# Start-up of the cross-attention stage: load order on the sync queue, placement of the latent weight split, and the order of the mask and score matmuls in the first slot

A Trainium2 kernel in raw Bass, reviewed for correctness before it was run.

## The reference

~~~python
import numpy as np
import jax
import jax.numpy as jnp
def _softmax(x, axis=-1):
    return jax.nn.softmax(x, axis=axis)
def _gelu(x):
    return jax.nn.gelu(x, approximate=True)
def _silu(x):
    return jax.nn.silu(x)
def _sigmoid(x):
    return jax.nn.sigmoid(x)
def _layernorm(x, axis=-1, eps=1e-05):
    m = jnp.mean(x, axis=axis, keepdims=True)
    v = jnp.var(x, axis=axis, keepdims=True)
    return (x - m) / jnp.sqrt(v + eps)
def _scatter_add(tgt, idx, src, axis=0):
    return tgt.at[idx].add(src)
def _segment_sum(src, seg, n):
    return jax.ops.segment_sum(src, seg, n)
kernel_name = 'mk_perceiver_d1_seqx_r4_199f71'
def setup_inputs(seed: int=0):
    np.random.seed(seed)
    _w = jnp.asarray
    def _rec_inputs():
        import jax
        import jax.numpy as jnp
        _rk = jax.random.key(seed)
        x = -0.000125 + 0.9999 * jax.random.normal(jax.random.fold_in(_rk, 1), (32, 64, 512), jnp.float32)
        _lenS = 64 - jax.random.randint(jax.random.fold_in(_rk, 7), (32,), 0, max(1, 64 // 4) + 1, jnp.int32)
        _lenS2 = 256 - jax.random.randint(jax.random.fold_in(_rk, 8), (32,), 0, max(1, 256 // 4) + 1, jnp.int32)
        _ctx_2048P = jax.random.normal(jax.random.fold_in(_rk, 11), (32, 16, 512), jnp.float32)
        _ctx_2048c = jax.random.dirichlet(jax.random.fold_in(_rk, 511), 0.3 * jnp.ones((16,), jnp.float32), (32, 256))
        _ctx_2048t = jnp.einsum('bsk,bkd->bsd', _ctx_2048c, _ctx_2048P)
        _ctx_2048t = _ctx_2048t * jax.lax.rsqrt(jnp.mean(jnp.square(_ctx_2048t)) + 1e-12) * 0.953939
        ctx_2048 = -0.000514642 + 1.00011 * (_ctx_2048t + 0.3 * jax.random.normal(jax.random.fold_in(_rk, 611), (32, 256, 512), jnp.float32))
        _validS = jnp.arange(64)[None, :] < _lenS[:, None]
        _validS2 = jnp.arange(256)[None, :] < _lenS2[:, None]
        _causal = jnp.tril(jnp.ones((64, 64), dtype=bool))
        mask_BxS2_bk0 = jnp.logical_not(jnp.broadcast_to(_validS2[:, :], (32, 256)))
        return (x, ctx_2048, mask_BxS2_bk0)
    x, ctx_2048, mask_BxS2_bk0 = _rec_inputs()
    def _L0_xattn_setup():
        import jax, jax.numpy as jnp
        import numpy as np
        key = jax.random.key(seed)
        k1, k2, k3 = jax.random.split(key, 3)
        B, S, D, M = (8, 512, 512, 128)
        hidden_states = jax.random.normal(k1, (B, S, D), dtype=jnp.float32)
        memory_tokens = jax.random.normal(k2, (B, M, D), dtype=jnp.float32)
        memory_mask = jax.random.randint(k3, (B, M), 0, 2).astype(jnp.bool_)
        return {'hidden_states': hidden_states, 'memory_tokens': memory_tokens, 'memory_mask': memory_mask}
    _L0_xattn_all = _L0_xattn_setup()
    _L0_xattn_in = {k: v for k, v in _L0_xattn_all.items() if k in ()}
    del _L0_xattn_all
    def _L0_attn_setup():
        import jax, jax.numpy as jnp
        import numpy as np
        import math
        B, S, HID = (1, 512, 512)
        H, QLR, KVLR = (16, 384, 128)
        NOPE, ROPE, VD = (128, 64, 128)
        QKD = NOPE + ROPE
        def rmsnorm(x, w, eps=1e-06):
            v = jnp.mean(x * x, axis=-1, keepdims=True)
            return w * (x * jax.lax.rsqrt(v + eps))
        def rope_tables(seq_len, dim):
            inv_freq = 1.0 / 10000.0 ** (jnp.arange(0, dim, 2, dtype=jnp.float32) / dim)
            t = jnp.arange(seq_len, dtype=jnp.float32)[:, None]
            freqs = t * inv_freq[None, :]
            freqs = jnp.concatenate([freqs, freqs], axis=-1)
            return (jnp.cos(freqs), jnp.sin(freqs))
        def rotate_half(x):
            x1, x2 = jnp.split(x, 2, axis=-1)
            return jnp.concatenate([-x2, x1], axis=-1)
        key = jax.random.key(seed)
        ks = jax.random.split(key, 8)
        s = 0.02
        return {'x': jax.random.normal(ks[0], (B, S, HID), jnp.float32), 'wq_a_w': jax.random.normal(ks[1], (QLR, HID), jnp.float32) * s, 'wq_a_b': jnp.zeros((QLR,), jnp.float32), 'q_norm_w': jnp.ones((QLR,), jnp.float32), 'wq_b_w': jax.random.normal(ks[2], (H * QKD, QLR), jnp.float32) * s, 'wq_b_b': jnp.zeros((H * QKD,), jnp.float32), 'wkv_a_w': jax.random.normal(ks[3], (KVLR + ROPE, HID), jnp.float32) * s, 'wkv_a_b': jnp.zeros((KVLR + ROPE,), jnp.float32), 'kv_norm_w': jnp.ones((KVLR,), jnp.float32), 'wkv_b_w': jax.random.normal(ks[4], (H * (NOPE + VD), KVLR), jnp.float32) * s, 'wo_w': jax.random.normal(ks[5], (HID, H * VD), jnp.float32) * s, 'wo_b': jnp.zeros((HID,), jnp.float32)}
    _L0_attn_all = _L0_attn_setup()
    _L0_attn_in = {k: v for k, v in _L0_attn_all.items() if k in ('wq_a_w', 'wq_a_b', 'q_norm_w', 'wq_b_w', 'wq_b_b', 'wkv_a_w', 'wkv_a_b', 'kv_norm_w', 'wkv_b_w', 'wo_w', 'wo_b')}
    del _L0_attn_all
    def _L0_ffn_setup():
        import jax, jax.numpy as jnp
        import numpy as np
        HID = 512
        INTER = 2048
        NEXP = 8
        TOPK = 2
        EPS = 1e-05
        def _mock_fused_moe(x, selected_experts, routing_weights, expert_weight):
            y = jnp.einsum('bsh,hd->bsd', x, expert_weight)
            scale = routing_weights.sum(axis=-1, keepdims=True)
            return y * scale
        key = jax.random.key(seed)
        ks = jax.random.split(key, 6)
        s = lambda fan_in: 1.0 / np.sqrt(fan_in)
        return {'hidden_states': jax.random.normal(ks[0], (4, 1024, HID), dtype=jnp.float32), 'gate_w': jax.random.uniform(ks[1], (HID, NEXP), jnp.float32, -s(HID), s(HID)), 'up_w': jax.random.uniform(ks[2], (HID, INTER), jnp.float32, -s(HID), s(HID)), 'down_w': jax.random.uniform(ks[3], (INTER, HID), jnp.float32, -s(INTER), s(INTER)), 'expert_weight': jax.random.normal(ks[4], (HID, HID), dtype=jnp.float32), 'ln_gamma': jnp.ones((HID,), jnp.float32), 'ln_beta': jnp.zeros((HID,), jnp.float32)}
    _L0_ffn_all = _L0_ffn_setup()
    _L0_ffn_in = {k: v for k, v in _L0_ffn_all.items() if k in ('gate_w', 'up_w', 'down_w', 'expert_weight', 'ln_gamma', 'ln_beta')}
    del _L0_ffn_all
    return {'x': x, 'ctx_2048': ctx_2048, 'mask_BxS2_bk0': mask_BxS2_bk0, 'L0_attn_wq_a_w': _L0_attn_in['wq_a_w'], 'L0_attn_wq_a_b': _L0_attn_in['wq_a_b'], 'L0_attn_q_norm_w': _L0_attn_in['q_norm_w'], 'L0_attn_wq_b_w': _L0_attn_in['wq_b_w'], 'L0_attn_wq_b_b': _L0_attn_in['wq_b_b'], 'L0_attn_wkv_a_w': _L0_attn_in['wkv_a_w'], 'L0_attn_wkv_a_b': _L0_attn_in['wkv_a_b'], 'L0_attn_kv_norm_w': _L0_attn_in['kv_norm_w'], 'L0_attn_wkv_b_w': _L0_attn_in['wkv_b_w'], 'L0_attn_wo_w': _L0_attn_in['wo_w'], 'L0_attn_wo_b': _L0_attn_in['wo_b'], 'L0_ffn_gate_w': _L0_ffn_in['gate_w'], 'L0_ffn_up_w': _L0_ffn_in['up_w'], 'L0_ffn_down_w': _L0_ffn_in['down_w'], 'L0_ffn_expert_weight': _L0_ffn_in['expert_weight'], 'L0_ffn_ln_gamma': _L0_ffn_in['ln_gamma'], 'L0_ffn_ln_beta': _L0_ffn_in['ln_beta']}
def reference(x, ctx_2048, mask_BxS2_bk0, L0_attn_wq_a_w, L0_attn_wq_a_b, L0_attn_q_norm_w, L0_attn_wq_b_w, L0_attn_wq_b_b, L0_attn_wkv_a_w, L0_attn_wkv_a_b, L0_attn_kv_norm_w, L0_attn_wkv_b_w, L0_attn_wo_w, L0_attn_wo_b, L0_ffn_gate_w, L0_ffn_up_w, L0_ffn_down_w, L0_ffn_expert_weight, L0_ffn_ln_gamma, L0_ffn_ln_beta):
    import jax
    import jax.numpy as jnp
    def _L0_xattn_ref(hidden_states, memory_tokens, memory_mask):
        import jax, jax.numpy as jnp
        import numpy as np
        B, S, D = hidden_states.shape
        scale = 1.0 / jnp.sqrt(jnp.asarray(D, hidden_states.dtype))
        scores = jnp.einsum('bsd,bmd->bsm', hidden_states, memory_tokens) * scale
        neg_inf = jnp.asarray(-1e+30, scores.dtype)
        scores = jnp.where(memory_mask[:, None, :], scores, neg_inf)
        attn = jax.nn.softmax(scores, axis=-1)
        readout = jnp.einsum('bsm,bmd->bsd', attn, memory_tokens)
        valid_b = jnp.any(memory_mask, axis=-1)
        out = jnp.where(valid_b[:, None, None], readout, jnp.zeros_like(readout))
        return out
    def _L0_attn_ref(x, wq_a_w, wq_a_b, q_norm_w, wq_b_w, wq_b_b, wkv_a_w, wkv_a_b, kv_norm_w, wkv_b_w, wo_w, wo_b):
        import jax, jax.numpy as jnp
        import numpy as np
        import math
        B, S, HID = (1, 512, 512)
        H, QLR, KVLR = (16, 384, 128)
        NOPE, ROPE, VD = (128, 64, 128)
        QKD = NOPE + ROPE
        def rmsnorm(x, w, eps=1e-06):
            v = jnp.mean(x * x, axis=-1, keepdims=True)
            return w * (x * jax.lax.rsqrt(v + eps))
        def rope_tables(seq_len, dim):
            inv_freq = 1.0 / 10000.0 ** (jnp.arange(0, dim, 2, dtype=jnp.float32) / dim)
            t = jnp.arange(seq_len, dtype=jnp.float32)[:, None]
            freqs = t * inv_freq[None, :]
            freqs = jnp.concatenate([freqs, freqs], axis=-1)
            return (jnp.cos(freqs), jnp.sin(freqs))
        def rotate_half(x):
            x1, x2 = jnp.split(x, 2, axis=-1)
            return jnp.concatenate([-x2, x1], axis=-1)
        bs, seq_len, _ = x.shape
        q = x @ wq_a_w.T + wq_a_b
        q = rmsnorm(q, q_norm_w)
        q = q @ wq_b_w.T + wq_b_b
        q = q.reshape(bs, seq_len, H, QKD)
        q_nope, q_pe = (q[..., :NOPE], q[..., NOPE:])
        kv_full = x @ wkv_a_w.T + wkv_a_b
        kv, k_pe = (kv_full[..., :KVLR], kv_full[..., KVLR:])
        cos, sin = rope_tables(seq_len, ROPE)
        cos4 = cos[None, :, None, :]
        sin4 = sin[None, :, None, :]
        q_pe = q_pe * cos4 + rotate_half(q_pe) * sin4
        k_pe = k_pe * cos[None] + rotate_half(k_pe) * sin[None]
        wkv_b = wkv_b_w.reshape(H, NOPE + VD, KVLR)
        q_nope = jnp.einsum('bshd,hdc->bshc', q_nope, wkv_b[:, :NOPE])
        kv = rmsnorm(kv, kv_norm_w)
        scores = (jnp.einsum('bshc,btc->bsht', q_nope, kv) + jnp.einsum('bshr,btr->bsht', q_pe, k_pe)) / math.sqrt(QKD)
        s_idx = jnp.arange(seq_len)
        mask = jnp.where(s_idx[None, :, None, None] >= s_idx[None, None, None, :], 0.0, -jnp.inf)
        scores = jax.nn.softmax(scores + mask, axis=-1)
        out = jnp.einsum('bsht,btc->bshc', scores, kv)
        out = jnp.einsum('bshc,hdc->bshd', out, wkv_b[:, NOPE:])
        out = out.reshape(bs, seq_len, H * VD)
        return out @ wo_w.T + wo_b
    def _L0_ffn_ref(hidden_states, gate_w, up_w, down_w, expert_weight, ln_gamma, ln_beta):
        import jax, jax.numpy as jnp
        import numpy as np
        HID = 512
        INTER = 2048
        NEXP = 8
        TOPK = 2
        EPS = 1e-05
        def _mock_fused_moe(x, selected_experts, routing_weights, expert_weight):
            y = jnp.einsum('bsh,hd->bsd', x, expert_weight)
            scale = routing_weights.sum(axis=-1, keepdims=True)
            return y * scale
        residuals = hidden_states
        logits = jnp.einsum('bsh,he->bse', hidden_states, gate_w)
        routing_weights, selected_experts = jax.lax.top_k(logits, TOPK)
        h = jnp.einsum('bsh,hi->bsi', residuals, up_w)
        h = jnp.square(jax.nn.relu(h))
        shared_out = jnp.einsum('bsi,ih->bsh', h, down_w)
        moe_out = _mock_fused_moe(hidden_states, selected_experts, routing_weights, expert_weight)
        y = shared_out + moe_out
        mu = y.mean(axis=-1, keepdims=True)
        var = jnp.mean(jnp.square(y - mu), axis=-1, keepdims=True)
        return (y - mu) * jax.lax.rsqrt(var + EPS) * ln_gamma + ln_beta
    x = x + _L0_xattn_ref(_layernorm(x, axis=-1), ctx_2048, mask_BxS2_bk0)
    x = x + _L0_attn_ref(_layernorm(x, axis=-1), L0_attn_wq_a_w, L0_attn_wq_a_b, L0_attn_q_norm_w, L0_attn_wq_b_w, L0_attn_wq_b_b, L0_attn_wkv_a_w, L0_attn_wkv_a_b, L0_attn_kv_norm_w, L0_attn_wkv_b_w, L0_attn_wo_w, L0_attn_wo_b)
    x = x + _L0_ffn_ref(_layernorm(x, axis=-1), L0_ffn_gate_w, L0_ffn_up_w, L0_ffn_down_w, L0_ffn_expert_weight, L0_ffn_ln_gamma, L0_ffn_ln_beta)
    return x
_drawn_inputs = setup_inputs
def setup_inputs(seed=0):
    import zlib
    import numpy as np
    out = dict(_drawn_inputs(seed))
    spreads = {'L0_attn_wq_a_b': (0.0, 2.0),
     'L0_attn_q_norm_w': (1.0, 0.6),
     'L0_attn_wq_b_b': (0.0, 2.0),
     'L0_attn_wkv_a_b': (0.0, 0.1),
     'L0_attn_kv_norm_w': (1.0, 0.6),
     'L0_attn_wo_b': (0.0, 0.1),
     'L0_ffn_ln_gamma': (1.0, 0.2),
     'L0_ffn_ln_beta': (0.0, 0.1)}
    factors = {'L0_attn_wq_a_w': 8.0, 'L0_attn_wq_b_w': 3.764, 'L0_ffn_up_w': 2.731}
    for name, (base, spread) in spreads.items():
        noise = np.random.default_rng([zlib.crc32(name.encode()), seed]).standard_normal(out[name].shape)
        drawn = base * np.exp(spread * noise) if base else spread * noise
        out[name] = jnp.asarray(drawn.astype(out[name].dtype))
    for name, factor in factors.items():
        out[name] = (out[name] * factor).astype(out[name].dtype)
    return out
~~~

## The kernel before

This version passed the check below.

Parts that the change does not touch are left out, as marked.

~~~python
from contextlib import ExitStack
import concourse.bass as bass
from concourse import mybir
F32 = mybir.dt.float32
F32R = mybir.dt.float32r
BF16 = mybir.dt.bfloat16
U8 = mybir.dt.uint8
U16 = mybir.dt.uint16
ALU = mybir.AluOpType
ACT = mybir.ActivationFunctionType
AX_X = mybir.AxisListType.X
P = 128
BATCH, SEQ, HID, CTX = 32, 64, 512, 256
TOK = BATCH * SEQ
PAIRS = TOK // P
KH = HID // P
HEADS, QLR, KVLR, NOPE, ROPE, VD = 16, 384, 128, 128, 64, 128
KQ = QLR // P
QKD = NOPE + ROPE
ZW = QLR + KVLR + ROPE
HP = HEADS // 2
VECTORS = HEADS + KQ
INTER, NEXP = 2048, 8
KI = INTER // P
BIG = 1e30
def mm3(nc, out, lhs, rhs, first=True, last=True):
    (lh, ll), (rh, rl) = lhs, rhs
    nc.tensor.matmul(out, lh, rl, start=first, stop=False)
    nc.tensor.matmul(out, ll, rh, start=False, stop=False)
    return nc.tensor.matmul(out, lh, rh, start=False, stop=last)
def bcast_rows(ap, rows=P):
    return ap.rearrange("(a d) -> a d", a=1).broadcast_to([rows, ap.shape[0]])
# ... lines 33 to 37 left out
BYTES = {F32: 4, F32R: 4, BF16: 2, U8: 1, U16: 2}
# ... lines 39 to 53 left out
WQ_COLS = HEADS * QKD
RAW_A, RAW_B = 2 * HEADS * P + KQ * WQ_COLS + 6 * HID, 10 * HID
OVER_X = 10
# ... lines 57 to 119 left out
class Banks:
    def __init__(self, nc, ctx):
        (self.turn0, self.free, self.score, self.prob, self.turn1, self.read, self.z0, self.z1) = (
            ctx.enter_context(nc.psum_tensor("b_" + n, [P, 512], F32))
            for n in "turn0 free score prob turn1 read z0 z1".split())
        self.ring = [self.turn0, self.free, self.score, self.prob]
def stage_x(nc, ctx, A, scratch, mem, banks, w):
    sb, pair = mem.rest, mem.rest.pair
    x_all = nc.alloc_sbuf_tensor_at("x_x_all", [P, PAIRS, HID], F32, offset=mem.x_tiles)
    RING = 4
    ctxT = mem.contexts("ctxT", [P, RING, KH, 2 * CTX])
    ctx_in = mem.contexts("ctx_in", [P, RING, KH, HID])
    ident = mem.ident
    w_hi = sb("w_hi", [P, KH, ZW], F32R)
    w_raw = nc.alloc_sbuf_tensor_at("x_w_raw", [P, KH, ZW], F32, offset=sb.at)
    w_lo = sb("w_lo", [P, KH, ZW], F32R)
    mask_u8 = sb("mask_u8", [BATCH, CTX], U8)
    picks = sb("picks", [P, PAIRS + CTX // P, P], U16)
    xn0 = sb("xn0", [P, HID])
    xnT0 = sb("xnT0", [P, KH, P])
    probs = sb("probs", [P, CTX])
    pT = sb("pT", [P, CTX // P, P])
    xn1 = sb("xn1", [P, HID])
    xnT1 = [pair("xnT1a", [P, KH, P]), pair("xnT1b", [P, KH, P])]
# ... lines 144 to 162 left out
    q_rstd = sb("q_rstd", [P, 2])
    b_turn0, b_turn1, b_score, b_prob, b_read = banks.turn0, banks.turn1, banks.score, banks.prob, banks.read
    b_z = [banks.z0, banks.z1]
    s = {n: ctx.enter_context(nc.semaphore("x_" + n)) for n in (
        "x_loaded0 x_loaded1 x_loaded2 x_loaded3 x_loaded4 x_loaded5 masks_loaded small_loaded w_loaded ctxT_first0 ctxT_first1 "
        "ctxT_loaded0 ctxT_loaded1 ctxT_loaded2 ctxT_loaded3 ctx_loaded0 ctx_loaded1 ctx_loaded2 ctx_loaded3 x1_first x1_rest "
        "z_stored0 z_stored1 pool_setup consts masks_built w_hi w_lo "
        "stats0 var0 eps0 rstd0 shift0 norm0 turned0 xT0 stats1 var1 eps1 rstd1 shift1 norm1 turned1 xT1_hi xT1_lo "
        "scored maxed exped inverted validated p_turned pT "
        "read x1_done z_made z_biased squared q_var q_rstd q_scaled z_parts z_kv z_rope").split()}
    x_t = A["x"].rearrange("(t b) s d -> t (b s) d", b=2)
    x1_t = scratch["x1"].rearrange("(t p) d -> t p d", p=P)
    z_t = scratch["z"].rearrange("(t p) d -> t p d", p=P)
    mask_rows = picks[:, PAIRS:].bitcast(BF16).rearrange("p a n -> p (a n)")
    XR = 6
    QUERIES_AT = (11, 12, 12, 13, 13, 13)
    ZH = ZW // 2
# ... lines 180 to 188 left out
        eng.dma_start(z_t[p], zbuf[:, par]).then_inc(s[f"z_stored{par}"], 16)
    def sync(sp):
        def load_x(p):
            if p >= XR:
                sp.wait_ge(s[f"x_loaded{p % XR}"], 16 * (p // XR))
            sp.dma_start(x_all[:, p], x_t[p]).then_inc(s[f"x_loaded{p % XR}"], 16)
        def load_ctxT(p):
            if p >= RING:
                sp.wait_ge(s["scored"], p - RING + 1)
            sp.dma_start(ctxT[:, p % RING], A["ctx_turned"][p]).then_inc(s[f"ctxT_loaded{p % RING}"], 16)
        def load_ctx(p):
            if p >= RING:
                sp.wait_ge(s["read"], p - RING + 1)
            sp.dma_start(ctx_in[:, p % RING], A["ctx_rows"][p]).then_inc(s[f"ctx_loaded{p % RING}"], 16)
        def store_z(p, par):
            write_z(sp, p, par)
        def store_x1(first, n, done):
            sp.wait_ge(s["x1_done"], first + n)
            sp.dma_start(x1_t[first:first + n].rearrange("t p d -> p t d"), x_all[:, first:first + n]).then_inc(s[done], 16)
        def slot(p, par):
            if has(p + 6):
                load_x(p + 6)
            if has(p + 4):
                load_ctxT(p + 4)
            if has(p + 3):
                load_ctx(p + 3)
            if p == 2:
                w.load_vectors(sp)
            if p == 10:
                w.load_keys(sp)
            for c in range(w.QUERY_LOADS):
                if p == QUERIES_AT[c]:
                    w.load_queries(sp, c)
            if p == PAIRS - 3:
                store_x1(0, OVER_X, "x1_first")
            if p == PAIRS - 2:
                w.load_values(sp)
            if p == PAIRS - 1:
                sp.wait_ge(s["x1_first"], 16)
                w.load_last(sp)
                store_x1(OVER_X, PAIRS - 1 - OVER_X, "x1_rest")
        def first_ctxT(h):
            sp.dma_start(ctxT[:, 0, 2 * h:2 * h + 2], A["ctx_turned"][0, :, 2 * h:2 * h + 2]).then_inc(s[f"ctxT_first{h}"], 16)
        load_x(0)
        first_ctxT(0)
        load_x(1)
        first_ctxT(1)
        sp.dma_start(mask_u8[:], A["mask_BxS2_bk0"]).then_inc(s["masks_loaded"], 16)
        sp.wait_ge(s["pool_setup"], 2)
        sp.dma_start(picks[0:BATCH, 0:PAIRS].rearrange("p a n -> p (a n)"), A["picks"]).then_inc(s["masks_loaded"], 16)
        load_x(2)
        load_ctxT(1)
        load_ctx(0)
        load_x(3)
        load_ctxT(2)
        load_ctx(1)
        load_x(4)
        sp.dma_start(w_raw[:], A["w_latent"].rearrange("(k p) n -> p k n", p=P)).then_inc(s["w_loaded"], 16)
        load_ctxT(3)
        load_ctx(2)
        load_x(5)
        sp.dma_start(small[:], A["small"]).then_inc(s["small_loaded"], 16)
        slots(slot)
        return dict(store_z=store_z, store_x1=store_x1)
    def gpsimd(pool):
        g = nc.gpsimd
        held = pool.alloc_register("x_pool_held")
        g.memset(ident[:], 0.0).then_inc(s["pool_setup"], 1)
        g.memset(neg_half[:], -0.5).then_inc(s["consts"], 1)
        g.memset(mem.eps[:], 1e-5).then_inc(s["consts"], 1)
        pool.wait_ge(s["pool_setup"], 1)
        g.affine_select(out=ident[:], in_=ident[:], compare_op=ALU.not_equal, fill=1.0, base=0,
                        pattern=[[-1, P]], channel_multiplier=1).then_inc(s["consts"], 1)
        g.memset(picks[:].bitcast(F32), 0.0).then_inc(s["pool_setup"], 1)
        def rstd_of(k, p):
            pool.wait_ge(s["consts"], 3)
            pool.wait_ge(s[f"norm{k}"], p)
            pool.wait_ge(s[f"eps{k}"], p + 1)
            g.tensor_tensor(rstd[k][:], var_eps[k][:], neg_half[:, 0:1], ALU.pow).then_inc(s[f"rstd{k}"], 1)
            n = count(pool, held, p + 1)
            pool.wait_ge(s["consts"], 3)
            pool.wait_ge(s[f"rstd{k}"], n)
            g.tensor_scalar(shift[k][:], mean_var[k][:, 0:1], rstd[k][:], -1.0, ALU.mult, ALU.mult).then_inc(s[f"shift{k}"], 1)
        def latent_rstd(p):
            pool.wait_ge(s["q_scaled"], p)
            pool.wait_ge(s["z_kv"], p)
            pool.wait_ge(s["q_var"], 2 * (p + 1))
            g.tensor_tensor(q_rstd[:], q_var[:], neg_half[:], ALU.pow).then_inc(s["q_rstd"], 1)
        def rotate(p, par):
            k, h = zb[:, par, QLR + KVLR:ZW], ROPE // 2
            pool.wait_ge(s["small_loaded"], 16)
            pool.wait_ge(s["z_rope"], p)
            pool.wait_ge(s["z_biased"], 2 * (p + 1))
            g.tensor_tensor(rope_tmp[:, 0, :], k, cos, ALU.mult).then_inc(s["z_parts"], 1)
            g.tensor_tensor(rope_tmp[:, 1, 0:h], k[:, h:ROPE], sin[:, 0:h], ALU.mult).then_inc(s["z_parts"], 1)
            g.tensor_tensor(rope_tmp[:, 1, h:ROPE], k[:, 0:h], sin[:, h:ROPE], ALU.mult).then_inc(s["z_parts"], 1)
            pool.wait_ge(s[f"z_stored{par}"], 8 * (p - par))
            pool.wait_ge(s["z_parts"], 3 * (p + 1))
            g.tensor_tensor(zbuf[:, par, QLR + KVLR:ZW], rope_tmp[:, 0, :], rope_tmp[:, 1, :], ALU.add).then_inc(s["z_rope"], 1)
        def slot(p, par):
            if has(p + 2):
                rstd_of(0, p + 2)
            if has(p - 4):
                latent_rstd(p - 4)
                rotate(p - 4, par)
            if has(p - 1):
                rstd_of(1, p - 1)
            if p == 2:
                pool.wait_ge(s["w_loaded"], 16)
                g.tensor_copy(w_hi[:], w_raw[:]).then_inc(s["w_hi"], 1)
        rstd_of(0, 0)
        rstd_of(0, 1)
        slots(slot)
        return dict(latent_rstd=latent_rstd, rstd_of=rstd_of, rotate=rotate)
    def scalar(act):
        a = nc.scalar
        flat = "p k n -> p (k n)"
        def norm(k, p, dst, src):
            act.wait_ge(s[f"shift{k}"], p + 1)
            act.wait_ge(s[f"turned{k}"], p)
            a.activation(dst[:], src, ACT.Identity, scale=rstd[k][:], bias=shift[k][:]).then_inc(s[f"norm{k}"], 1)
        def turned0(p):
            act.wait_ge(s["turned0"], p + 1)
            act.wait_ge(s["scored"], p)
            a.copy(xnT0[:].rearrange(flat), b_turn0[:]).then_inc(s["xT0"], 1)
        def turned1_hi(p, par):
            act.wait_ge(s["turned1"], p + 1)
            if not isinstance(p, int) or p >= 2:
                act.wait_ge(s["z_made"], 2 * (p - 1))
            a.copy(xnT1[par][0][:].rearrange(flat), b_turn1[:]).then_inc(s["xT1_hi"], 1)
        def exp(p):
            act.wait_ge(s["maxed"], p + 1)
            act.wait_ge(s["p_turned"], p)
            act.wait_ge(s["validated"], p)
            a.activation(probs[:], b_score[:, 0:CTX], ACT.Exp, bias=negmax[:], accum_out=esum[:]).then_inc(s["exped"], 1)
        def turned_probs(p):
            act.wait_ge(s["p_turned"], p + 1)
            act.wait_ge(s["read"], p)
            a.copy(pT[:].rearrange(flat), b_prob[:, 0:CTX]).then_inc(s["pT"], 1)
        def squares(p, par):
            act.wait_ge(s["z_biased"], 2 * (p + 1))
# ... lines 330 to 360 left out
    def vector(dve):
        v = nc.vector
        held = dve.alloc_register("x_dve_held")
        flat = "p k n -> p (k n)"
        def split(lo, src, hi, done):
            v.tensor_tensor(lo, src, hi.bitcast(F32), ALU.subtract).then_inc(done, 1)
        def var(k, p, src):
# ... lines 368 to 391 left out
        def turned1_lo(p, par):
            dve.wait_ge(s["xT1_hi"], p + 1)
            if not isinstance(p, int) or p >= 2:
                dve.wait_ge(s["z_made"], 2 * (p - 1))
            split(xnT1[par][1][:].rearrange(flat), b_turn1[:], xnT1[par][0][:].rearrange(flat), s["xT1_lo"])
        def maximum(p):
            dve.wait_ge(s["scored"], p + 1)
            dve.wait_ge(s["validated"], p)
            v.tensor_reduce(negmax[:], b_score[:, 0:CTX], AX_X, ALU.max, negate=True).then_inc(s["maxed"], 1)
        def validate(p):
            dve.wait_ge(s["exped"], p + 1)
            v.reciprocal(rinv[:], esum[:]).then_inc(s["inverted"], 1)
            dve.wait_ge(s["inverted"], p + 1)
            dve.wait_ge(s["maxed"], p + 1)
            dve.wait_ge(s["x1_done"], p)
            v.scalar_tensor_tensor(rvalid[:], negmax[:], BIG / 2, rinv[:], ALU.is_lt, ALU.mult).then_inc(s["validated"], 1)
        def residual(p):
            dve.wait_ge(s["read"], p + 1)
            dve.wait_ge(s["validated"], p + 1)
            v.scalar_tensor_tensor(x_all[:, p], b_read[:], rvalid[:], x_all[:, p], ALU.mult, ALU.add).then_inc(s["x1_done"], 1)
            dve.wait_ge(s["x_loaded0"], 16)
            dve.wait_ge(s["x1_done"], p + 1)
            var(1, p, x_all[:, p])
        def bias(p, par):
            for n in range(2):
                dve.wait_ge(s["small_loaded"], 16)
                dve.wait_ge(s["z_made"], 2 * p + n + 1)
                if not isinstance(p, int) or p >= 2:
                    dve.wait_ge(s["q_scaled"], p - 1)
                    dve.wait_ge(s["z_parts"], 3 * (p - 1))
                cols = slice(ZH * n, ZH * n + ZH)
                v.tensor_tensor(zb[:, par, cols], b_z[n][:, 0:ZH], qkv_b[:, cols], ALU.add).then_inc(s["z_biased"], 1)
        def slot(p, par):
            maximum(p)
            if has(p + 2):
                first_var(p + 2)
            if has(p - 4):
                latent_var(p - 4)
            if has(p - 1):
                residual(p - 1)
            if has(p - 2):
                turned1_lo(p - 2, par)
            validate(p)
            if has(p - 4):
                latent_kv(p - 4, par)
            if has(p - 3):
                bias(p - 3, 1 - par)
            if p == PAIRS - 3:
                w.columns(dve)
            if p == 2:
                dve.wait_ge(s["w_hi"], 1)
                split(w_lo[:].rearrange(flat), w_raw[:].rearrange(flat), w_hi[:].rearrange(flat), s["w_lo"])
        first_var(0)
        first_var(1)
        dve.wait_ge(s["masks_loaded"], 32)
        v.tensor_scalar(mask_rows[0:BATCH], mask_u8[:], BIG, -BIG, ALU.mult, ALU.add).then_inc(s["masks_built"], 1)
        slots(slot)
        return dict(turned1_lo=turned1_lo, latent_var=latent_var, residual=residual,
                    latent_kv=latent_kv, bias=bias)
    def tensor(pe):
        t = nc.tensor
        def turn(dst, src, n=KH):
            for k in range(n):
                last = t.transpose(dst[:, P * k:P * k + P], src[:, P * k:P * k + P], ident[:])
            return last
        def turn0(p):
            pe.wait_ge(s["norm0"], p + 1)
            pe.wait_ge(s["xT0"], p)
            turn(b_turn0, xn0).then_inc(s["turned0"], 1)
        def turn1(p):
            pe.wait_ge(s["norm1"], p + 1)
            pe.wait_ge(s["xT1_lo"], p)
            turn(b_turn1, xn1).then_inc(s["turned1"], 1)
        def project(p, par):
            (xnT1_hi, xnT1_lo) = xnT1[par]
            pe.wait_ge(s["xT1_lo"], p + 1)
            if isinstance(p, int) and p == 0:
                pe.wait_ge(s["w_lo"], 1)
            for n in range(2):
                pe.wait_ge(s["z_biased"], 2 * p)
                cols = slice(ZH * n, ZH * n + ZH)
                for k in range(KH):
                    mm = mm3(nc, b_z[n][:, 0:ZH], (xnT1_hi[:, k], xnT1_lo[:, k]), (w_hi[:, k, cols], w_lo[:, k, cols]),
                             k == 0, k == KH - 1)
                mm.then_inc(s["z_made"], 1)
        def score(p):
            pe.wait_ge(s["xT0"], p + 1)
            pe.wait_ge(s["exped"], p)
            if p:
                pe.wait_ge(s[f"ctxT_loaded{p % RING}"], 16 * (p // RING + (1 if p % RING else 0)))
            if p == 0:
                pe.wait_ge(s["masks_built"], 1)
            t.matmul(b_score[:, 0:CTX], picks[:, p].bitcast(BF16), mask_rows, start=True, stop=False)
            for k in range(KH):
                if p == 0 and k % 2 == 0:
                    pe.wait_ge(s[f"ctxT_first{k // 2}"], 16)
                for b in range(2):
                    rows = slice(SEQ * b, SEQ * b + SEQ)
                    mm = t.matmul(b_score[rows, 0:CTX], xnT0[:, k, rows], ctxT[:, p % RING, k, CTX * b:CTX * b + CTX],
                                  start=False, stop=k == KH - 1)
            mm.then_inc(s["scored"], 1)
        def read(p):
            pe.wait_ge(s["pT"], p + 1)
            pe.wait_ge(s[f"ctx_loaded{p % RING}"], 16 * (p // RING + 1))
            pe.wait_ge(s["x1_done"], p)
            chunks = CTX // P
            for c in range(chunks):
                for b in range(2):
                    rows = slice(SEQ * b, SEQ * b + SEQ)
                    mm = t.matmul(b_read[rows], pT[:, c, rows], ctx_in[:, p % RING, chunks * b + c],
                                  start=c == 0, stop=c == chunks - 1)
            mm.then_inc(s["read"], 1)
        def slot(p, par):
            score(p)
            if has(p - 1):
                read(p - 1)
            if has(p - 2):
                turn1(p - 2)
            if has(p + 1):
                turn0(p + 1)
            if has(p - 3):
                project(p - 3, 1 - par)
            pe.wait_ge(s["exped"], p + 1)
            pe.wait_ge(s["pT"], p)
            turn(b_prob, probs, CTX // P).then_inc(s["p_turned"], 1)
            if p == PAIRS - 3:
                w.turn_vectors(pe)
        pe.wait_ge(s["consts"], 3)
        turn0(0)
        slots(slot)
        return dict(read=read, project=project, turn1=turn1)
    def tiles_stored(eng):
        eng.wait_ge(s["x1_first"], 16)
        eng.wait_ge(s["x1_rest"], 32)
    def over(eng):
        for par in range(2):
            eng.wait_ge(s[f"z_stored{par}"], 8 * PAIRS)
    return dict(sync=sync, gpsimd=gpsimd, scalar=scalar, vector=vector, tensor=tensor,
                tiles_stored=tiles_stored, over=over, s=s)
def stage_m(nc, ctx, A, scratch, mem, banks, w, x):
    NP_COLS = HEADS * NOPE
    T2 = 2
    GROUPS = PAIRS // T2
    HU = 4
    UNITS = HEADS // HU
    PE_COLS = HU * ROPE
    if True:
        def sem_set(names):
            return {n: ctx.enter_context(nc.semaphore("m_" + n)) for n in names.split()}
# ... lines 541 to 546 left out
        z_loaded = ctx.enter_context(nc.semaphore("m_z_loaded"))
# ... lines 548 to 561 left out
        HB = T2 * HU
# ... lines 563 to 583 left out
        SCALE = float(QKD) ** -0.5
# ... lines 585 to 592 left out
        def runs(g, n, lag=0):
            if not isinstance(g, int):
                return True
            u = UNITS * g + n - lag
            return 0 <= u < UNITS * GROUPS
        def has_next(g):
            return not isinstance(g, int) or g + 1 < GROUPS
        def sync(sp):
# ... lines 601 to 619 left out
            def slot(g, n, u, z_read):
                swap(u)
                if n == 0:
# ... lines 623 to 626 left out
                    else:
                        z_read()
                if n == 2 and runs(g, n, UNITS):
                    store_x2(g - 1)
                    sp.wait_ge(s["x2_stored"], 16 * g)
# ... lines 632 to 667 left out
        def scalar(act):
# ... lines 669 to 701 left out
            def slot(g, n, u, values_hi):
# ... lines 703 to 705 left out
                if runs(g, n):
                    for h in range(HU):
                        q_part(n, u, h)
                if head and u == 0:
                    for j in range(3):
                        values_hi(HEADS - w.LATE + j)
                if runs(g, n, 1):
                    probs(u - 1)
                if head and u == 1:
                    for j in range(3, w.LATE):
                        values_hi(HEADS - w.LATE + j)
                if n == 3 and has_next(g):
                    for j in range(T2):
                        latent(g + 1, j)
# ... lines 720 to 722 left out
                if runs(g, n):
                    if n == 0:
                        values(g)
                    if n == 3 and has_next(g):
                        keys(g + 1)
            return dict(latent=latent, keys=keys, exp=exp,
                        groups=lambda values_hi: slots(act, lambda g, n, u: slot(g, n, u, values_hi)), q_part=q_part,
                        probs=probs, out=out)
        def vector(dve):
            v = nc.vector
            def split(lo, src, hi, done):
                v.tensor_tensor(lo, src, hi.bitcast(F32), ALU.subtract).then_inc(done, 1)
            def latent(g, j):
                dve.wait_ge(s["zq_hi"], 2 * g + (j + 1))
                split(zT_lo[:, 0:KQ, P * j:P * j + P], b_z[j][:, 0:KQ * P].rearrange("p (k n) -> p k n", k=KQ),
                      zT_hi[:, 0:KQ, P * j:P * j + P], s["zq_lo"])
            def values(g):
                dve.wait_ge(s["kv_hi"], g + 1)
                split(kv_lo[:], z_in[:, :, QLR:QLR + KVLR], kv_hi[:], s["kv_lo"])
            def rotate(n, u):
                def times(table, dst, done):
# ... lines 744 to 753 left out
            def probs(u):
                dve.wait_ge(s["pT_hi"], u + 1)
                split(pT_lo, b_p[:], pT_hi, s["pT_lo"])
            def out(u, b):
                dve.wait_ge(s["oT_hi"], 2 * u + (b + 1))
                split(oT_lo.rearrange("p h (j b q) -> p b j h q", j=T2, b=2)[:, b],
                      b_q[b][:].rearrange("p (j h q) -> p j h q", j=T2, h=HU),
                      oT_hi.rearrange("p h (j b q) -> p b j h q", j=T2, b=2)[:, b], s["oT_lo"])
# ... lines 762 to 786 left out
            def slot(g, n, u, values_lo):
# ... lines 788 to 790 left out
                if runs(g, n):
                    rotate(n, u)
                if head and u == 0:
                    for j in range(3):
                        values_lo(HEADS - w.LATE + j)
                if runs(g, n, 1):
                    invert(u - 1)
                if runs(g, n, 1):
                    probs(u - 1)
                if head and u == 1:
                    for j in range(3, w.LATE):
                        values_lo(HEADS - w.LATE + j)
                if n == 3 and has_next(g):
                    for j in range(T2):
                        latent(g + 1, j)
                if n == 1 and runs(g, n, 2):
                    residual(g - 1)
                if runs(g, n, 1):
# ... lines 809 to 820 left out
        def tensor(pe):
# ... lines 822 to 838 left out
            def rope_half(g, n, u, m):
# ... lines 840 to 846 left out
                for k in range(KQ):
                    mm = mm3(nc, b_r[:, T2 * P * m:T2 * P * (m + 1)], (wq_hi[:, k, cols], wq_lo[:, k, cols]),
                             (zT_hi[:, k], zT_lo[:, k]), k == 0, k == KQ - 1)
                if m == HU // 2 - 1:
                    mm.then_inc(s["rope_made"], 1)
            def turn_scores(u):
                pe.wait_ge(s["masked"], 2 * (u + 1))
                turn(b_sc, lambda k: scT[:, P * k:P * k + P], HB // 2).then_inc(s["s_turned"], 1)
            def q_unit(g, n, u):
                if not (isinstance(u, int) and u < 2):
                    pe.wait_ge(s["oT_lo"], 2 * (u - 1))
                for h in range(HU):
                    cols = slice(NOPE * (HU * n + h), NOPE * (HU * n + h) + NOPE)
                    for k in range(KQ):
                        mm = mm3(nc, b_q[h // 2][:, 256 * (h % 2):256 * (h % 2) + 256], (wq_hi[:, k, cols], wq_lo[:, k, cols]),
                                 (zT_hi[:, k], zT_lo[:, k]), k == 0, k == KQ - 1)
                    if h % 2:
                        mm.then_inc(s["q_made"], 1)
            def turn_probs(u):
                pe.wait_ge(s["normed"], u + 1)
                turn(b_p, lambda k: e[:, 2 * k:2 * k + 2].rearrange("p b k -> p (b k)"), HB // 2).then_inc(s["p_turned"], 1)
            def project(g, n, u, j):
# ... lines 869 to 873 left out
                for h in range(HU):
                    w = HU * n + h
                    mm = mm3(nc, b_w[j][:], (oT_hi[:, h, tok], oT_lo[:, h, tok]), (wvo_hi[:, w], wvo_lo[:, w]),
                             w == 0, w == HEADS - 1)
                if j == T2 - 1:
                    mm.then_inc(s["oT_used"], 1)
            def weigh(g, u, next_q):
                pe.wait_ge(s["kv_lo"], g + 1)
# ... lines 882 to 884 left out
                for j in range(T2):
                    cols = slice(HU * SEQ * j, HU * SEQ * (j + 1))
                    for n, (kv, p) in enumerate(((kv_hi, pT_lo), (kv_lo, pT_hi), (kv_hi, pT_hi))):
                        for b in range(2):
                            rows = slice(SEQ * b, SEQ * b + SEQ)
                            mm = t_.matmul(b_q[b][:, cols], kv[rows, j], p[rows, cols], start=n == 0, stop=n == 2)
                mm.then_inc(s["pv"], 1)
            def scores(g, u):
                pe.wait_ge(s["q_done"], 4 * (u + 1))
# ... lines 894 to 897 left out
                for j in range(T2):
                    for h in range(2):
                        for b in range(2):
                            rows, tok = slice(SEQ * b, SEQ * b + SEQ), slice(SEQ * (2 * j + b), SEQ * (2 * j + b) + SEQ)
                            t_.matmul(out[h][rows, j], keys_all[:, 0, j, b], qT[:, h::2, tok], start=j == 0, stop=False)
                for j in range(T2):
                    for h in range(2):
                        for b in range(2):
                            rows, of = slice(SEQ * b, SEQ * b + SEQ), slice(SEQ * h, SEQ * h + SEQ)
                            tok = slice(SEQ * (2 * j + b), SEQ * (2 * j + b) + SEQ)
                            mm = t_.matmul(out[h][rows, j], keys_all[of, 1, j, b], qpe[of, :, tok], start=False,
                                            stop=j == T2 - 1)
                mm.then_inc(s["scored"], 1)
            def slot(g, n, u, fill_values):
                def before(lag):
# ... lines 913 to 952 left out
class Weights:
    R = 4
    KEY_FILLS = HEADS // R * KQ
    FILLS = KEY_FILLS + HEADS
    ROPE_ROUNDS = 2
    QUERY_LOADS = 6
    RAW_LOADS = 1 + QUERY_LOADS
    LATE = 5
    def __init__(self, nc, ctx, A, mem, banks):
# ... lines 962 to 964 left out
        self.s = {n: ctx.enter_context(nc.semaphore("w_" + n)) for n in
# ... lines 966 to 977 left out
    KQ_FILLS = KQ
# ... lines 979 to 1001 left out
    def tensor(self, pe):
        t, s, mem = self.nc.tensor, self.s, self.mem
        def fill_keys(f):
# ... lines 1005 to 1010 left out
            for j in range(self.R):
                mm = t.matmul(self.bank(f)[:, NOPE * j:NOPE * j + NOPE],
                              mem.wq_raw[:, k, NOPE * (first + j):NOPE * (first + j) + NOPE],
                              mem.keys_raw[:, first + j], start=True, stop=True)
            mm.then_inc(s["filled"], 1)
        def fill_bias(x):
            pe.wait_ge(x["s"]["z_biased"], 2 * PAIRS)
            pe.wait_ge(s["cols"], 2)
            for j in range(HEADS):
                mm = t.matmul(self.banks.z1[:, j:j + 1], mem.keys_raw[:, j], self.b_col[:, j:j + 1], start=True, stop=True)
            mm.then_inc(s["biased"], 1)
        def fill_values(j):
            f = self.KEY_FILLS + j
            pe.wait_ge(s["last_loaded"], 48)
            late = f - (self.FILLS - self.LATE)
            pe.wait_ge(s["lo"], f - (self.R - 1) if late < 0 else f - late if late < 3 else f - 2)
            t.matmul(self.bank(f)[:], mem.values_raw[:, j], mem.out_raw[:, j], start=True, stop=True).then_inc(s["filled"], 1)
        return dict(fill_keys=fill_keys, fill_bias=fill_bias, fill_values=fill_values)
    def scalar(self, act):
# ... lines 1030 to 1070 left out
def stage_f(nc, ctx, A, scratch, out, mem, banks, m):
    T2 = 2
    GROUPS = PAIRS // T2
    HALF = HID // 2
    def sem_set(names):
        return {n: ctx.enter_context(nc.semaphore("f_" + n)) for n in names.split()}
# ... lines 1077 to 1090 left out
    UNITS = KI // 2
    UP_CHUNKS, DOWN_CHUNKS = UNITS, 4
# ... lines 1093 to 1104 left out
    EX_CHUNK = UP_CHUNKS
    CHUNKS = len(chunks)
    FLIGHT = 3
    w_loaded = [ctx.enter_context(nc.semaphore(f"f_w_loaded{n}")) for n in range(FLIGHT)]
# ... lines 1109 to 1116 left out
    def sync(sp):
# ... lines 1118 to 1127 left out
        def second_x2():
            sp.dma_start(x2[1][:], x2_t[1]).then_inc(s["x2_loaded1"], 16)
        def slot(i, par, last=False):
            sp.wait_ge(s["out_done"], 2 * i)
            sp.dma_start(out_t[i - 1], x2[1 - par][:]).then_inc(s[f"out_stored{1 - par}"], 16)
# ... lines 1133 to 1142 left out
    def gpsimd(pool):
# ... lines 1144 to 1149 left out
        def scale_gamma(i):
            for j in range(T2):
                pool.wait_ge(s["norm1"], 2 * i + j + 1)
                g.tensor_tensor(y[:, j], y[:, j], gamma[:], ALU.mult).then_inc(s["scaled1"], 1)
        def slot(i, par, first=False, last=False):
            for n in range(UNITS):
                if first and n == 0:
# ... lines 1157 to 1178 left out
    def scalar(act):
        a = nc.scalar
        def round_weights(c):
            hi, raw, _, _ = chunks[c]
            act.wait_ge(w_loaded[c % FLIGHT], loaded_after[c])
            a.copy(hi, raw).then_inc(s["w_hi"], 1)
        def turned(i, j):
            act.wait_ge(s["turned"], 2 * i + j + 1)
# ... lines 1187 to 1193 left out
        def h_round(i, n):
            act.wait_ge(s["squared"], UNITS * i + n + 1)
            act.wait_ge(s["down"], 2 * i)
            a.copy(hT_hi[:, 2 * n:2 * n + 2].rearrange("p m n -> p (m n)"), h[:, n % 2]).then_inc(s["h_hi"], 1)
        def finish(i, last=False):
            for j in range(T2):
                act.wait_ge(s["sum2"], 2 * i + j + 1)
# ... lines 1201 to 1203 left out
            if not last:
                turned(i + 1, 0)
                turned(i + 1, 1)
        def slot(i, par, last=False):
            for n in range(UNITS):
                relu(i, n)
# ... lines 1210 to 1213 left out
    def vector(dve):
# ... lines 1215 to 1232 left out
        def split_weights(c):
            dve.wait_ge(s["w_hi"], c + 1)
            hi, raw, lo, _ = chunks[c]
            v.tensor_tensor(lo, raw, hi.bitcast(F32), ALU.subtract).then_inc(s["w_lo"], 1)
        def turned(i, j):
            dve.wait_ge(s["xT_hi"], 2 * i + j + 1)
# ... lines 1239 to 1248 left out
        def finish(i, par):
            for j in range(T2):
                dve.wait_ge(s["scaled1"], 2 * i + j + 1)
                dve.wait_ge(s["x2_beta"], 2 * (i + 1))
                v.tensor_tensor(x2[par][:, j], x2[par][:, j], y[:, j], ALU.add).then_inc(s["out_done"], 1)
        def after_units(i, par, last=False):
            seen = count(dve, held, 2 * i + 2)
            dve.wait_ge(s["x2_loaded0"], 16)
# ... lines 1257 to 1274 left out
            if last:
                norm1(i)
                finish(i, par)
        def slot(i, par, last=False):
            for n in range(UNITS):
                square(i, n)
# ... lines 1281 to 1291 left out
    def tensor(pe):
        t = nc.tensor
        def turn(i, j, first=False):
            pe.wait_ge(s["norm0"], 2 * i + j + 1)
            if not first or j:
# ... lines 1297 to 1300 left out
        def up(i, n):
            if n == 0:
                pe.wait_ge(s["xT_lo"], 2 * (i + 1))
            if isinstance(i, int) and i == 0:
                pe.wait_ge(s["w_lo"], n + 1)
            if not isinstance(i, int) or i or n >= 2:
                pe.wait_ge(s["relu"], UNITS * i + n - 1)
            for m in range(2):
                cols = slice(P * (2 * n + m), P * (2 * n + m) + P)
                for k in range(KH):
                    mm = mm3(nc, b_u[n % 2][:, T2 * P * m:T2 * P * (m + 1)], (up_hi[:, k, cols], up_lo[:, k, cols]),
                             (xnT_hi[:, k], xnT_lo[:, k]), k == 0, k == KH - 1)
            mm.then_inc(s["up"], 1)
        def after_units(i, first=False, last=False):
            if first:
                pe.wait_ge(s["w_lo"], EX_CHUNK + 1)
            pe.wait_ge(s["weighted"], 4 * i)
            for j in range(T2):
# ... lines 1319 to 1322 left out
                for k in range(KH):
                    mm = mm3(nc, b_g[:, HALF * j:HALF * j + HALF], (xnT_hi[:, k, cols], xnT_lo[:, k, cols]),
                             (ex_hi[:, k, NEXP + HALF:], ex_lo[:, k, NEXP + HALF:]), k == 0, k == KH - 1)
                mm.then_inc(s["expert"], 1)
            if not last:
                turn(i + 1, 0)
# ... lines 1329 to 1331 left out
            for j in range(T2):
                cols = slice(P * j, P * j + P)
                pe.wait_ge(s["summed"], 2 * i)
                for n in range(KI):
                    if first and j == 0 and n % (KI // DOWN_CHUNKS) == 0:
                        pe.wait_ge(s["w_lo"], EX_CHUNK + 2 + n // (KI // DOWN_CHUNKS))
                    mm = mm3(nc, b_d[j][:], (hT_hi[:, n, cols], hT_lo[:, n, cols]), (down_hi[:, n], down_lo[:, n]),
                             n == 0, n == KI - 1)
                mm.then_inc(s["down"], 1)
                if j == 0 and not last:
                    turn(i + 1, 1)
        def slot(i, par, last=False):
            for n in range(UNITS):
                up(i, n)
# ... lines 1346 to 1348 left out
def program(nc, A, scratch, out):
    with ExitStack() as ctx:
        mem, banks = Memory(nc), Banks(nc, ctx)
        weights = Weights(nc, ctx, A, mem, banks)
        X = stage_x(nc, ctx, A, scratch, mem, banks, weights)
        M = stage_m(nc, ctx, A, scratch, mem, banks, weights, X)
        F = stage_f(nc, ctx, A, scratch, out, mem, banks, M)
        L = PAIRS - 1
        G, U = PAIRS // 2 - 1, HEADS * PAIRS // 8 - 1
# ... lines 1358 to 1610 left out
_INS = ["x", "mask_BxS2_bk0", "L0_attn_wo_b", "L0_ffn_gate_w", "L0_ffn_up_w", "L0_ffn_down_w", "L0_ffn_expert_weight", "L0_ffn_ln_gamma",
# ... lines 1612 to 1618 left out
def rope_tables_turned():
    import numpy as np
    cos, sin = rope_tables()
    return np.ascontiguousarray(np.concatenate([cos, cos], 1).T), np.ascontiguousarray(np.concatenate([-sin, -sin], 1).T)
def picks():
    import numpy as np
    one = 0x3F80
# ... lines 1626 to 1628 left out
def laid_out(inputs):
# ... lines 1630 to 1636 left out
    return {
        "small": np.concatenate([np.concatenate([np.concatenate(rope_tables(), 1)] * 2, 0), np.tile(rows, (P, 1))], 1),
# ... lines 1639 to 1649 left out
def kernel(**inputs):
# ... lines 1651 to 1658 left out
    A = {n: nc.dram_tensor(n + "_dram", a.shape, mybir.dt.from_np(a.dtype), kind="ExternalInput").ap()
         for n, a in arrays.items()}
    out = nc.dram_tensor("out_dram", (BATCH, SEQ, HID), F32, kind="ExternalOutput").ap()
    scratch = {n: nc.dram_tensor(n + "_scratch", shape, F32, kind="Internal").ap()
# ... lines 1663 to 1667 left out
~~~

## The change

The change shortens the head of the first stage. The sync queue brings the second half of the first turned context, the later x tiles and `ctxT` slot 3 forward, ahead of the large latent weight. VectorE takes the low-part split of that weight in slot 3, just before the first `bias`, so slot 2 no longer ends on the weight load. In slot 0 the score products open the PSUM accumulation and the mask product closes it, so TensorE can start before the mask rows are built; later slots keep the mask first.

~~~diff
--- before.py
+++ after.py
@@ -230,24 +230,24 @@
         def first_ctxT(h):
             sp.dma_start(ctxT[:, 0, 2 * h:2 * h + 2], A["ctx_turned"][0, :, 2 * h:2 * h + 2]).then_inc(s[f"ctxT_first{h}"], 16)
         load_x(0)
         first_ctxT(0)
+        first_ctxT(1)
         load_x(1)
-        first_ctxT(1)
         sp.dma_start(mask_u8[:], A["mask_BxS2_bk0"]).then_inc(s["masks_loaded"], 16)
         sp.wait_ge(s["pool_setup"], 2)
         sp.dma_start(picks[0:BATCH, 0:PAIRS].rearrange("p a n -> p (a n)"), A["picks"]).then_inc(s["masks_loaded"], 16)
         load_x(2)
+        load_x(3)
         load_ctxT(1)
         load_ctx(0)
-        load_x(3)
+        load_x(4)
         load_ctxT(2)
         load_ctx(1)
-        load_x(4)
+        load_x(5)
+        load_ctxT(3)
         sp.dma_start(w_raw[:], A["w_latent"].rearrange("(k p) n -> p k n", p=P)).then_inc(s["w_loaded"], 16)
-        load_ctxT(3)
         load_ctx(2)
-        load_x(5)
         sp.dma_start(small[:], A["small"]).then_inc(s["small_loaded"], 16)
         slots(slot)
         return dict(store_z=store_z, store_x1=store_x1)
     def gpsimd(pool):
@@ -433,15 +433,15 @@
                 turned1_lo(p - 2, par)
             validate(p)
             if has(p - 4):
                 latent_kv(p - 4, par)
+            if p == 3:
+                dve.wait_ge(s["w_hi"], 1)
+                split(w_lo[:].rearrange(flat), w_raw[:].rearrange(flat), w_hi[:].rearrange(flat), s["w_lo"])
             if has(p - 3):
                 bias(p - 3, 1 - par)
             if p == PAIRS - 3:
                 w.columns(dve)
-            if p == 2:
-                dve.wait_ge(s["w_hi"], 1)
-                split(w_lo[:].rearrange(flat), w_raw[:].rearrange(flat), w_hi[:].rearrange(flat), s["w_lo"])
         first_var(0)
         first_var(1)
         dve.wait_ge(s["masks_loaded"], 32)
         v.tensor_scalar(mask_rows[0:BATCH], mask_u8[:], BIG, -BIG, ALU.mult, ALU.add).then_inc(s["masks_built"], 1)
@@ -478,18 +478,20 @@
             pe.wait_ge(s["xT0"], p + 1)
             pe.wait_ge(s["exped"], p)
             if p:
                 pe.wait_ge(s[f"ctxT_loaded{p % RING}"], 16 * (p // RING + (1 if p % RING else 0)))
-            if p == 0:
-                pe.wait_ge(s["masks_built"], 1)
-            t.matmul(b_score[:, 0:CTX], picks[:, p].bitcast(BF16), mask_rows, start=True, stop=False)
+            if p:
+                t.matmul(b_score[:, 0:CTX], picks[:, p].bitcast(BF16), mask_rows, start=True, stop=False)
             for k in range(KH):
                 if p == 0 and k % 2 == 0:
                     pe.wait_ge(s[f"ctxT_first{k // 2}"], 16)
                 for b in range(2):
                     rows = slice(SEQ * b, SEQ * b + SEQ)
                     mm = t.matmul(b_score[rows, 0:CTX], xnT0[:, k, rows], ctxT[:, p % RING, k, CTX * b:CTX * b + CTX],
-                                  start=False, stop=k == KH - 1)
+                                  start=p == 0 and k == 0, stop=p != 0 and k == KH - 1)
+            if p == 0:
+                pe.wait_ge(s["masks_built"], 1)
+                mm = t.matmul(b_score[:, 0:CTX], picks[:, p].bitcast(BF16), mask_rows, start=False, stop=True)
             mm.then_inc(s["scored"], 1)
         def read(p):
             pe.wait_ge(s["pT"], p + 1)
             pe.wait_ge(s[f"ctx_loaded{p % RING}"], 16 * (p // RING + 1))
~~~

## The check

The check is the build for the chip, then a run in the instruction-level simulator with its race detector on. The run must end, and the outputs must be finite and agree with the reference within bounds. The ways it can end:

A. it passes
B. a data race: two accesses to the same memory (SBUF, PSUM or DRAM) that nothing orders, a PSUM bank conflict among them
C. a semaphore race: a wait that different increments can meet, or an increment or clear that is not ordered with a wait and can change what the wait sees
D. deadlock or hang: instructions wait on each other for ever, whether the build finds the cycle, the simulator stops, or the run times out
E. NaN or inf turns up in an output or on the way
F. wrong values: finite, but they differ from the reference by more than the check allows
G. a read of memory that was never written or still holds another tile's data, or an access out of bounds
H. the build refuses the kernel: no space, an operand or instruction that the hardware rules do not allow, or a check of the builder such as low-precision accumulation
I. the chip stops the program with an error

## The review, before the run

**PSUM accumulation in `score(0)`: the riskiest edit.**
- The opening matmul used to cover all 128 partitions. Now two matmuls open, one per half, with `start=p == 0 and k == 0`.
- Each start clears written-bits over the bank and the quadrants its output touches (Trainium skill, PSUM page). Rows 0:64 are quadrants 0–1 and rows 64:128 are quadrants 2–3, so the second start leaves the first half's bits set.
- For k = 1..3 both halves accumulate. The mask matmul with `start=False, stop=True` then finds every bit of columns 0:256 set and adds.
- `read` already uses this pattern in the passing version: `start=c == 0` with the halves as the inner loop in one bank. The simulator therefore accepts two half-bank starts.
- For p ≥ 1 the expressions reduce to `start=False` and `stop=k == KH - 1`, behind the full mask matmul with `start=True`, as before.
- p must be a Python int here, because `s[f"ctxT_loaded{p % RING}"]` needs a real name.

**Numerics of the swapped order.** The mask value is 0 or about -1e30. Score plus 0 is the score, and score plus -1e30 rounds to the mask value, as before. Fully masked rows still fail the `BIG / 2` test in `validate`.

**Mask operands.** PE waits `masks_built` ≥ 1 before the slot-0 mask matmul.
- That wait covers the DVE write of `mask_rows`. Through `masks_loaded` 32 and `pool_setup` 2 it also covers the picks DMA and the Pool memset.
- Slots 1 and later read them after this wait in PE program order.

**The `scored` increment.** It sits on the last PE instruction of `score(p)`, now the mask matmul at p = 0.
- PE matmuls complete in order, so `scored` ≥ 1 still covers the reads of `xnT0` and `ctxT[:, 0]`. `turned0(1)` and `load_ctxT(4)` stay safe.
- `maximum(0)` cannot see a partial sum. There is still one increment per slot.

**`w_lo`: possible deadlock.** `project(0)` runs in PE slot 3 and waits `w_lo` ≥ 1. The split now follows `validate(3)` and precedes `bias(0)`, which waits for `z_made` from that same `project(0)`; this is the right side. Among what DVE needs in slot 3 before the split:
- `scored` ≥ 4 and `read` ≥ 3, both from PE slot 3 ahead of `project(0)`.
- `xT1_hi` ≥ 2, from `turn1(1)`, also ahead of `project(0)`.
- `exped` ≥ 4: `exp(3)` needs `maxed` 4, `validated` 3 and `p_turned` 3, and the last of these comes from PE slot 2.
- `w_hi`, from Pool slot 2, which needs only the weight DMA.

None of these needs `project(0)` by itself. The exception would be ACT running `turned_probs(3)` before `turned1_hi(1)` in its slot: `turned_probs(3)` needs the transpose that PE issues after `project(0)`. The ACT slot body is not shown. That order would stall ACT behind PE's long projection while DVE waits for `xT1_hi` before `validate`, so it is unlikely. This is the place that deserves the least trust.

**`w_raw` and `w_lo` storage.** They share an address through `offset=sb.at`. The split is an exact in-place elementwise subtract, still behind `w_hi`, which follows Pool's read. PE reads `w_lo` only after the semaphore.

**Sync queue.**
- Every moved load has an index inside its first ring turn, so none gains a wait. Each x tile and `ctxT` slot keeps its own semaphore and total.
- `masks_loaded` still ends at 32, and `small` and `w_raw` are still issued before `slots(slot)`.
- Destinations are disjoint and consumers wait per slot, so order affects only timing.

**Shapes, space and dtypes.** There are no new tiles or operand shapes. FP32 matmuls with `start=True` and BF16 mask products in the same group both existed already. Only columns 0:256 of `b_score` are read, and all of them are written.

Chances: A 91%, B 2%, C 1%, D 3%, E 0.5%, F 1%, G 0.5%, H 0.5%, I 0.5%.

Forecast: A.

## The result

The version passed the check. It also gave the right result on a Trainium2 chip.

## An earlier try

An earlier version of this change deadlocked:

~~~text
DeadlockException: Deadlock detected!
simulate(): machine quiescent with 6 timeline(s) still parked — deadlock:
  core 0 I-1462: parked on SemWait { wait: SyncWait { sync_type: semaphore, id: 161, ant_name: Some("x_p_turned"), wait_mode: sem_ge_imm, wait_value: Some(4), wait_reg: None }, receive_overhead_ns: 4 }
  core 0 I-205: parked on SemWait { wait: SyncWait { sync_type: semaphore, id: 156, ant_name: Some("x_scored"), wait_mode: sem_ge_imm, wait_value: Some(5), wait_reg: None }, receive_overhead_ns: 0 }
  core 0 I-2926: parked on SemWait { wait: SyncWait { sync_type: semaphore, id: 165, ant_name: Some("x_z_made"), wait_mode: sem_ge_imm, wait_value: Some(1), wait_reg: None }, receive_overhead_ns: 7 }
  core 0 I-2928: parked on DeviceAcquire { device: Engine { engine: DVE, component: WAIT_STAGE }, role: OTHER, parts: DeviceParts { mask: 65535, mode: 0 } }
  core 0 I-4811: parked on SemWait { wait: SyncWait { sync_type: semaphore, id: 138, ant_name: Some("x_w_lo"), wait_mode: sem_ge_imm, wait_value: Some(1), wait_reg: None }, receive_overhead_ns: 12 }
[cut]
~~~

From that version to this one:

~~~diff
--- before.py
+++ after.py
@@ -428,25 +428,25 @@
             if has(p - 4):
                 latent_var(p - 4)
             if has(p - 1):
                 residual(p - 1)
             if has(p - 2):
                 turned1_lo(p - 2, par)
             validate(p)
             if has(p - 4):
                 latent_kv(p - 4, par)
+            if p == 3:
+                dve.wait_ge(s["w_hi"], 1)
+                split(w_lo[:].rearrange(flat), w_raw[:].rearrange(flat), w_hi[:].rearrange(flat), s["w_lo"])
             if has(p - 3):
                 bias(p - 3, 1 - par)
             if p == PAIRS - 3:
                 w.columns(dve)
-            if p == 3:
-                dve.wait_ge(s["w_hi"], 1)
-                split(w_lo[:].rearrange(flat), w_raw[:].rearrange(flat), w_hi[:].rearrange(flat), s["w_lo"])
         first_var(0)
         first_var(1)
         dve.wait_ge(s["masks_loaded"], 32)
         v.tensor_scalar(mask_rows[0:BATCH], mask_u8[:], BIG, -BIG, ALU.mult, ALU.add).then_inc(s["masks_built"], 1)
         slots(slot)
         return dict(turned1_lo=turned1_lo, latent_var=latent_var, residual=residual,
                     latent_kv=latent_kv, bias=bias)
     def tensor(pe):
         t = nc.tensor
~~~

## Which parts matter

Each of these was run through the same check:

- the change without its part at lines 437 to 437 (from `if has(p - 3):`) of the kernel before: deadlocked ("DeadlockException: Deadlock detected! / simulate(): machine quiescent with 6 timeline(s) still parked — deadlock: /   core 0 I-1462: parked on SemWait { wait: SyncWait { sync_type: semaphore, id: 161, ant_name: Some("x_p_turned"), wait_mode: sem_ge_imm, wait_value: Some(4), wait_reg: None }, receive_overhead_ns: 4 }")

## Why

**Placement of the `w_lo` split.** This place is decided by a run.
- In the earlier try, DVE's slot 3 held `bias(0)` first and the split after it. `bias(0)` waits `dve.wait_ge(s["z_made"], 2 * p + n + 1)`, which is 1 for p = 0, n = 0.
- PE's slot 3 holds `project(0)`. Its `pe.wait_ge(s["w_lo"], 1)` stands before its `mm.then_inc(s["z_made"], 1)`.
- So DVE waited for PE's `z_made`, and PE waited for a `w_lo` that DVE would raise only after `bias(0)`. The log shows both waits parked: `x_z_made` at 1 and `x_w_lo` at 1.
- The other semaphore waits in the part of the log shown fit as followers. `x_p_turned` at 4 needs the slot-3 transposes, which PE issues after `project(0)`. `x_scored` at 5 needs `score(4)`, one PE slot later.
- This version puts the split between `validate(3)` and `bias(0)`. `w_lo` is raised before DVE stops for `z_made`, so the cycle is cut.

**Whether DVE can reach the split while PE stands at `project(0)`.** The earlier try answers this too.
- DVE was parked in `bias(0)` while `w_lo` was still 0. It had therefore passed `residual(2)`, `turned1_lo(1)` and `validate(3)` without any help from `project(0)`.
- `turned1_lo(1)` waits `xT1_hi` ≥ 2, so ACT had already done `turned1_hi(1)`. It did not sit behind a wait for the slot-3 transposes.

**The part left out.** The change without its part at line 437 also deadlocked, with the same first parked wait. Read as the diff stands, that run removes the old split and adds no new one, so `w_lo` never rises. It shows that the inserted split is needed. The exact side of `bias` is shown by the earlier try.

**PSUM accumulation in `score(0)`.**
- The k = 0 matmuls have `start=p == 0 and k == 0`, one on rows 0:64 and one on rows 64:128. By the Trainium skill's PSUM page a start clears written-bits over one bank and the quadrants written. These two clear different quadrants, so neither undoes the other.
- Later k, with `start=False`, and the mask matmul, with `start=False, stop=True`, add on top.
- On the chip, leaving `start=True` on the moved mask matmul would have cleared the bits and overwritten the scores (not run).

**The `scored` increment.** `mm` is rebound to the mask matmul at p = 0, so `mm.then_inc(s["scored"], 1)` fires after the full sum. Had `mm` kept the last score product, `maximum(0)` could have read the bank before the mask was added (not run).

**Mask operands.** `pe.wait_ge(s["masks_built"], 1)` moved down together with the slot-0 mask matmul, which still follows it. Later slots follow it in PE order.

**Sync queue.** The moved `load_x` calls have p < `XR` = 6, and the moved `load_ctxT` calls have p < `RING` = 4. Neither gains a wait, and every semaphore keeps its total.

**Not settled.** No run isolates the new load order or the new matmul order; their safety rests on reading and on the pass. Whether the head of the stage became shorter is not shown. The full ACT slot body is not shown either.

## On a chip

The version is reported to have given the right result on a Trainium2 chip, so the split start in `score(0)` worked there. By the Trainium skill's PSUM page, wrongly shared written-bits on the chip give wrong numbers without an error, so in general a comparison on the chip is still needed after a simulator pass. Timing on the chip is not shown.

## The review in hindsight

The forecast was right. The step that decided it was: "The split now follows `validate(3)` and precedes `bias(0)`, which waits for `z_made` from that same `project(0)`; this is the right side." The earlier try had the split on the other side and hung on exactly those two waits.

The review kept one doubt, ACT running `turned_probs(3)` before `turned1_hi(1)`, because the ACT slot was not in view, and called it unlikely because that order would stall ACT behind the projection. The earlier try's log closes it: DVE was already past `turned1_lo(1)` while PE still waited on `w_lo`.

One statement was too short: "`w_hi`, from Pool slot 2, which needs only the weight DMA." In Pool's slot 2 the copy stands after `rstd_of(0, 4)` and `rstd_of(1, 1)`. It therefore also stands behind `norm0` ≥ 4, `eps0` ≥ 5, `norm1` ≥ 1 and `eps1` ≥ 2. On the code shown, the DVE and PE work behind these comes before `project(0)`. The ACT order behind `norm0` and `norm1` is not in view, but the pass shows that `w_hi` rises without `project(0)`, which itself waits for the split, so the conclusion holds. The list of what the split depends on was nevertheless incomplete.

## What to carry to other kernels

When a producer is moved later in one engine's program, list every wait that now stands before it on that engine. Check that none needs the consumer that waits for the producer. Here one position inside the same slot separated a pass from a deadlock. When the order of matmuls in an accumulation group changes, check that the start flag is on the matmul that is now first in each bank and quadrant and on no later one there, that each operand wait still stands before the matmul that reads the operand, and that the completion increment is on the matmul that is now last or on a later PE matmul.
